# Redistributing the start-up hi/lo weight splits among GpSimd, ScalarE and VectorE, with the semaphores that guard them

A Trainium2 kernel in raw Bass, reviewed for correctness before it was run.

## The reference

~~~python
import numpy as np
import jax
import jax.numpy as jnp
def _softmax(x, axis=-1):
    return jax.nn.softmax(x, axis=axis)
def _gelu(x):
    return jax.nn.gelu(x, approximate=True)
def _silu(x):
    return jax.nn.silu(x)
def _sigmoid(x):
    return jax.nn.sigmoid(x)
def _layernorm(x, axis=-1, eps=1e-05):
    m = jnp.mean(x, axis=axis, keepdims=True)
    v = jnp.var(x, axis=axis, keepdims=True)
    return (x - m) / jnp.sqrt(v + eps)
def _scatter_add(tgt, idx, src, axis=0):
    return tgt.at[idx].add(src)
def _segment_sum(src, seg, n):
    return jax.ops.segment_sum(src, seg, n)
kernel_name = 'mk_adaln_ffn_d1_seqx_r8_79a960'
def setup_inputs(seed: int=0):
    np.random.seed(seed)
    _w = jnp.asarray
    def _rec_inputs():
        import jax
        import jax.numpy as jnp
        _rk = jax.random.key(seed)
        x = -7.109e-05 + 0.9999 * jax.random.normal(jax.random.fold_in(_rk, 1), (64, 32, 512), jnp.float32)
        _lenS = 32 - jax.random.randint(jax.random.fold_in(_rk, 7), (64,), 0, max(1, 32 // 4) + 1, jnp.int32)
        _lenS2 = 32 - jax.random.randint(jax.random.fold_in(_rk, 8), (64,), 0, max(1, 32 // 4) + 1, jnp.int32)
        itok_B_0_15 = jax.random.randint(jax.random.fold_in(_rk, 11), (64,), 0, 16, jnp.int32)
        return (x, itok_B_0_15)
    x, itok_B_0_15 = _rec_inputs()
    def _L0_cond_setup():
        import jax, jax.numpy as jnp
        import numpy as np
        NUM_CONDITIONS = 16
        IN_CH = 32
        OUT_CH = 32
        B = 64
        T = 512
        key = jax.random.key(seed)
        k_x, k_w, k_c = jax.random.split(key, 3)
        x = jax.random.normal(k_x, (B, IN_CH, T), dtype=jnp.float32)
        bound = float(np.sqrt(6.0 / IN_CH))
        weights = jax.random.uniform(k_w, (NUM_CONDITIONS, IN_CH, OUT_CH), dtype=jnp.float32, minval=-bound, maxval=bound)
        condition = jax.random.randint(k_c, (B,), 0, NUM_CONDITIONS, dtype=jnp.int64)
        return {'x': x, 'weights': weights, 'condition': condition}
    _L0_cond_all = _L0_cond_setup()
    _L0_cond_in = {k: v for k, v in _L0_cond_all.items() if k in ('weights',)}
    del _L0_cond_all
    def _L0_ffn_setup():
        import jax, jax.numpy as jnp
        import numpy as np
        N_EXPERTS = 28
        TOP_K = 2
        RANK = 8
        LORA_ALPHA = 16
        SCALING = LORA_ALPHA / RANK
        TEMP = 1.0
        key = jax.random.key(seed)
        ks = jax.random.split(key, 5)
        B, S, D_IN, D_OUT = (4, 256, 512, 512)
        x = jax.random.normal(ks[0], (B, S, D_IN), dtype=jnp.float32)
        base_W = jax.random.normal(ks[1], (D_OUT, D_IN), dtype=jnp.float32) * (1.0 / np.sqrt(D_IN))
        gate_W = jax.random.normal(ks[2], (N_EXPERTS, D_IN), dtype=jnp.float32) * (1.0 / np.sqrt(D_IN))
        lora_A = jax.random.normal(ks[3], (N_EXPERTS, RANK, D_IN), dtype=jnp.float32) * (1.0 / np.sqrt(D_IN))
        lora_B = jax.random.normal(ks[4], (N_EXPERTS, D_OUT, RANK), dtype=jnp.float32) * 0.01
        return {'x': x, 'base_W': base_W, 'gate_W': gate_W, 'lora_A': lora_A, 'lora_B': lora_B}
    _L0_ffn_all = _L0_ffn_setup()
    _L0_ffn_in = {k: v for k, v in _L0_ffn_all.items() if k in ('base_W', 'gate_W', 'lora_A', 'lora_B')}
    del _L0_ffn_all
    return {'x': x, 'itok_B_0_15': itok_B_0_15, 'L0_cond_weights': _L0_cond_in['weights'], 'L0_ffn_base_W': _L0_ffn_in['base_W'], 'L0_ffn_gate_W': _L0_ffn_in['gate_W'], 'L0_ffn_lora_A': _L0_ffn_in['lora_A'], 'L0_ffn_lora_B': _L0_ffn_in['lora_B']}
def reference(x, itok_B_0_15, L0_cond_weights, L0_ffn_base_W, L0_ffn_gate_W, L0_ffn_lora_A, L0_ffn_lora_B):
    import jax
    import jax.numpy as jnp
    def _L0_cond_ref(x, weights, condition):
        import jax, jax.numpy as jnp
        import numpy as np
        NUM_CONDITIONS = 16
        IN_CH = 32
        OUT_CH = 32
        B = 64
        T = 512
        W = weights[condition]
        return jnp.einsum('bct,bcd->bdt', x, W)
    def _L0_ffn_ref(x, base_W, gate_W, lora_A, lora_B):
        import jax, jax.numpy as jnp
        import numpy as np
        N_EXPERTS = 28
        TOP_K = 2
        RANK = 8
        LORA_ALPHA = 16
        SCALING = LORA_ALPHA / RANK
        TEMP = 1.0
        B, S, D_in = x.shape
        xf = x.reshape(B * S, D_in)
        base = xf @ base_W.T
        logits = xf @ gate_W.T
        top_vals, top_idx = jax.lax.top_k(logits, TOP_K)
        top_probs = jax.nn.softmax(top_vals / TEMP, axis=-1)
        N = xf.shape[0]
        gate_full = jnp.zeros((N, N_EXPERTS), dtype=xf.dtype).at[jnp.arange(N)[:, None], top_idx].add(top_probs)
        h = jnp.einsum('nd,erd->ner', xf, lora_A)
        h = h * (gate_full * SCALING)[:, :, None]
        lora_out = jnp.einsum('ner,eor->no', h, lora_B)
        out = base + lora_out
        return out.reshape(B, S, -1)
    x = x + _L0_ffn_ref(_L0_cond_ref(x, L0_cond_weights, itok_B_0_15), L0_ffn_base_W, L0_ffn_gate_W, L0_ffn_lora_A, L0_ffn_lora_B)
    return x
_drawn_inputs = setup_inputs
def setup_inputs(seed=0):
    import zlib
    import numpy as np
    out = dict(_drawn_inputs(seed))
    spreads = {}
    factors = {}
    for name, (base, spread) in spreads.items():
        noise = np.random.default_rng([zlib.crc32(name.encode()), seed]).standard_normal(out[name].shape)
        drawn = base * np.exp(spread * noise) if base else spread * noise
        out[name] = jnp.asarray(drawn.astype(out[name].dtype))
    for name, factor in factors.items():
        out[name] = (out[name] * factor).astype(out[name].dtype)
    return out
~~~

## The kernel before

This version passed the check below.

~~~python
from contextlib import ExitStack
import concourse.bass as bass
from concourse import mybir
F32 = mybir.dt.float32
F32R = mybir.dt.float32r
BF16 = mybir.dt.bfloat16
I32 = mybir.dt.int32
U32 = mybir.dt.uint32
ALU = mybir.AluOpType
ACT = mybir.ActivationFunctionType
P = 128
TOP8 = 8
SCALING = 16 / 8
AHEAD = 4
WARM_UP = 8
def mixed_lora_ffn(nc, x, condition, mix_weights, base_wT, hl_wT, lora_b, out):
    ROWS, T = x.shape
    _, NUM_COND, C = mix_weights.shape
    ER, D_OUT = lora_b.shape
    E = hl_wT.shape[1] - ER
    RANK = ER // E
    HL = ER + E
    BATCHES = P // C
    GROUPS = ROWS // P
    TC = T // P
    EC = 2
    EK = ER // EC
    assert GROUPS % 2 == 0 and T % P == 0 and EK <= P and HL <= 512 and D_OUT <= 512
    x_g = x.rearrange("(g p) t -> g p t", p=P)
    out_g = out.rearrange("(g p) t -> g p t", p=P)
    cond_g = condition.rearrange("(g b) -> g b", b=BATCHES)
    base_v = base_wT.rearrange("(k p) n -> p k n", p=P)
    hl_v = hl_wT.rearrange("(k p) n -> p k n", p=P)
    lora_b_v = lora_b.rearrange("(k p) n -> p k n", p=EK)
    with ExitStack() as ctx:
        def sb(name, shape, dt=F32):
            return ctx.enter_context(nc.sbuf_tensor(name, shape, dt))
        def ps(name, shape):
            return ctx.enter_context(nc.psum_tensor(name, shape, F32))
        def sem(name):
            return ctx.enter_context(nc.semaphore(name))
        x_all = sb("x_all", [P, GROUPS, T])
        mix_w = sb("mix_w", [P, NUM_COND, C])
        x_now = sb("x_now", [P, T])
        blocks = sb("blocks", [P, P])
        y_hi = [sb(f"y_hi{i}", [P, TC, P], F32R) for i in range(2)]
        y_lo = [sb(f"y_lo{i}", [P, TC, P], F32R) for i in range(2)]
        idle = sb("idle", [P, 512], BF16)
        hl_w = sb("hl_w", [P, TC, HL])
        hl_w_hi = sb("hl_w_hi", [P, TC, HL], F32R)
        hl_w_lo = sb("hl_w_lo", [P, TC, HL], F32R)
        base_w = sb("base_w", [P, TC, D_OUT])
        base_w_hi = sb("base_w_hi", [P, TC, D_OUT], F32R)
        base_w_lo = sb("base_w_lo", [P, TC, D_OUT], F32R)
        lb = sb("lb", [P, EC, D_OUT])
        lb_hi = sb("lb_hi", [P, EC, D_OUT], F32R)
        lb_lo = sb("lb_lo", [P, EC, D_OUT], F32R)
        gated = sb("gated", [P, ER])
        gT_hi = sb("gT_hi", [P, EC, P], F32R)
        gT_lo = sb("gT_lo", [P, EC, P], F32R)
        ident = sb("ident", [P, P])
        expert_i = sb("expert_i", [P, E], I32)
        expert = sb("expert", [P, E])
        logit = sb("logit", [P, E])
        top = sb("top", [P, TOP8])
        top_at = sb("top_at", [P, TOP8], U32)
        top_atf = sb("top_atf", [P, 2])
        ratio = sb("ratio", [P, 1])
        halfsum = sb("halfsum", [P, 1])
        norm = sb("norm", [P, 1])
        second = sb("second", [P, E])
        gate = sb("gate", [P, E])
        result = sb("result", [P, 2, D_OUT])
        yT_ps = ps("yT_ps", [P, TC, P])
        hl_ps = ps("hl_ps", [P, 512])
        gT_ps = ps("gT_ps", [P, EC, 256])
        out_ps = [ps(f"out_ps{i}", [P, D_OUT]) for i in range(3)]
        h_ps = hl_ps[:, 0:ER].rearrange("p (e r) -> p e r", r=RANK)
        blocks_zeroed = sem("blocks_zeroed")
        x_loaded = [sem(f"x_loaded{i}") for i in range(2)]
        x_now_loaded = sem("x_now_loaded")
        mix_w_loaded = sem("mix_w_loaded")
        idle_zeroed = sem("idle_zeroed")
        hl_w_loaded = sem("hl_w_loaded")
        base_w_loaded = [sem(f"base_w_loaded{k}") for k in range(TC)]
        lb_loaded = sem("lb_loaded")
        hl_w_hi_ready = sem("hl_w_hi_ready")
        hl_w_lo_ready = sem("hl_w_lo_ready")
        base_w_hi_ready = sem("base_w_hi_ready")
        base_w_lo_ready = sem("base_w_lo_ready")
        lb_hi_ready = sem("lb_hi_ready")
        lb_lo_ready = sem("lb_lo_ready")
        ident_zeroed = sem("ident_zeroed")
        ident_ready = sem("ident_ready")
        expert_i_ready = sem("expert_i_ready")
        expert_ready = sem("expert_ready")
        x_staged = sem("x_staged")
        blocks_placed = sem("blocks_placed")
        mixed = sem("mixed")
        y_hi_ready = sem("y_hi_ready")
        y_lo_ready = sem("y_lo_ready")
        hl_done = sem("hl_done")
        logit_ready = sem("logit_ready")
        top_ready = sem("top_ready")
        top_at_ready = sem("top_at_ready")
        top_atf_ready = sem("top_atf_ready")
        ratio_ready = sem("ratio_ready")
        halfsum_ready = sem("halfsum_ready")
        norm_ready = sem("norm_ready")
        second_ready = sem("second_ready")
        gate_ready = sem("gate_ready")
        gated_ready = sem("gated_ready")
        turned = sem("turned")
        gT_hi_ready = sem("gT_hi_ready")
        gT_lo_ready = sem("gT_lo_ready")
        out_done = sem("out_done")
        result_ready = sem("result_ready")
        stored = [sem(f"stored{i}") for i in range(2)]
        PAIRS = (GROUPS - 2) // 2
        block = ctx.enter_context(nc.Block())
        @block.sync
        def _(sp):
            def load(half, odd):
                g = 2 * half + odd
                if not isinstance(half, int) or half > 0:
                    sp.wait_ge(x_loaded[odd], 16 * half)
                sp.dma_start(x_all[:, bass.ds(g, 1), :].rearrange("p a t -> p (a t)"),
                             x_g[bass.ds(g, 1)].rearrange("a p t -> (a p) t")).then_inc(x_loaded[odd], 16)
            def store(half, odd):
                g = 2 * half + odd
                sp.wait_ge(result_ready, g + 1)
                sp.dma_start(out_g[bass.ds(g, 1)].rearrange("a p t -> (a p) t"),
                             result[:, odd, :]).then_inc(stored[odd], 16)
            sp.dma_start(mix_w[:], mix_weights).then_inc(mix_w_loaded, 16)
            sp.dma_start(hl_w[:], hl_v).then_inc(hl_w_loaded, 16)
            for k in range(TC):
                if k == TC - 1:
                    load(0, 1)
                sp.dma_start(base_w[:, k, :], base_v[:, k, :]).then_inc(base_w_loaded[k], 16)
            sp.dma_start(lb[0:EK], lora_b_v).then_inc(lb_loaded, 16)
            load(0, 0)
            for g in range(2, AHEAD):
                load(g // 2, g % 2)
            with sp.Fori(0, (GROUPS - AHEAD) // 2) as half:
                load(half + AHEAD // 2, 0)
                store(half, 0)
                load(half + AHEAD // 2, 1)
                store(half, 1)
            for g in range(GROUPS - AHEAD, GROUPS - 1):
                store(g // 2, g % 2)
            for n in range(2):
                cols = slice(n * D_OUT // 2, (n + 1) * D_OUT // 2)
                sp.wait_ge(result_ready, GROUPS + n)
                sp.dma_start(out_g[GROUPS - 1][:, cols], result[:, 1, cols]).then_inc(stored[1], 16)
            sp.wait_ge(stored[0], 16 * (GROUPS // 2))
            sp.wait_ge(stored[1], 16 * (GROUPS // 2 + 1))
        @block.gpsimd
        def _(pool):
            pick_regs = [pool.alloc_register(f"pick{b}") for b in range(BATCHES)]
            def place(g):
                pool.load(pick_regs, cond_g[bass.ds(g, 1), :])
                picks = [pool.snap(r, min_val=0, max_val=NUM_COND - 1) for r in pick_regs]
                pool.wait_ge(blocks_zeroed, 1)
                if isinstance(g, int) and g == 0:
                    pool.wait_ge(mix_w_loaded, 16)
                else:
                    pool.wait_ge(mixed, g)
                for b, pick in enumerate(picks):
                    own = slice(b * C, (b + 1) * C)
                    last = nc.gpsimd.tensor_copy(blocks[own, own],
                                                 mix_w[own, bass.ds(pick, 1), :].rearrange("p a d -> p (a d)"))
                last.then_inc(blocks_placed, 1)
            nc.gpsimd.memset(ident[:], 0.0).then_inc(ident_zeroed, 1)
            nc.gpsimd.iota(expert_i[:], pattern=[[1, E]], base=0, channel_multiplier=0).then_inc(expert_i_ready, 1)
            pool.wait_ge(ident_zeroed, 1)
            nc.gpsimd.affine_select(out=ident[:], in_=ident[:], compare_op=ALU.not_equal, fill=1.0, base=0,
                                    pattern=[[-1, P]], channel_multiplier=1).then_inc(ident_ready, 1)
            pool.wait_ge(expert_i_ready, 1)
            nc.gpsimd.tensor_copy(expert[:], expert_i[:]).then_inc(expert_ready, 1)
            pool.wait_ge(ident_ready, 1)
            pool.wait_ge(expert_ready, 1)
            place(0)
            place(1)
            pool.wait_ge(blocks_placed, 2)
            pool.wait_ge(lb_hi_ready, 1)
            nc.gpsimd.tensor_tensor(lb_lo[0:EK], lb[0:EK], lb_hi[0:EK].bitcast(F32), ALU.subtract
                                    ).then_inc(lb_lo_ready, 1)
            pool.wait_ge(lb_lo_ready, 1)
            with pool.Fori(2, GROUPS) as g:
                place(g)
        @block.scalar
        def _(act):
            act.dma_start(x_now[:], x_g[0]).then_inc(x_now_loaded, 16)
            def stage(half, odd):
                g = 2 * half + odd
                act.wait_ge(x_loaded[odd], 16 * (half + 1))
                act.wait_ge(mixed, g)
                nc.scalar.copy(x_now[:], x_all[:, bass.ds(g, 1), :].rearrange("p a t -> p (a t)")
                               ).then_inc(x_staged, 1)
            def mixed_hi(g, odd):
                act.wait_ge(mixed, g + 1)
                if not isinstance(g, int) or g > 1:
                    act.wait_ge(y_lo_ready, g - 1)
                nc.scalar.copy(y_hi[odd][:], yT_ps[:]).then_inc(y_hi_ready, 1)
            def gate_ratio(g):
                act.wait_ge(top_ready, g + 1)
                if not isinstance(g, int) or g > 0:
                    act.wait_ge(gate_ready, g)
                    act.wait_ge(halfsum_ready, g)
                nc.scalar.activation(ratio[:], top[:, 0:1], ACT.Exp, bias=top[:, 1:2], scale=-1.0
                                     ).then_inc(ratio_ready, 1)
                act.wait_ge(top_at_ready, g + 1)
                nc.scalar.copy(top_atf[:], top_at[:, 0:2]).then_inc(top_atf_ready, 1)
            def turned_hi(g):
                act.wait_ge(turned, g + 1)
                if not isinstance(g, int) or g > 0:
                    act.wait_ge(out_done, g)
                    act.wait_ge(gT_lo_ready, g)
                nc.scalar.copy(gT_hi[0:EK], gT_ps[0:EK, :, 0:P]).then_inc(gT_hi_ready, 1)
            def hl_w_split(k):
                nc.scalar.copy(hl_w_hi[:, k, :], hl_w[:, k, :]).then_inc(hl_w_hi_ready, 1)
            act.wait_ge(hl_w_loaded, 16)
            for k in range(TC):
                hl_w_split(k)
            mixed_hi(0, 0)
            for k in range(TC):
                act.wait_ge(base_w_loaded[k], 16)
                nc.scalar.copy(base_w_hi[:, k, :], base_w[:, k, :]).then_inc(base_w_hi_ready, 1)
            stage(0, 1)
            gate_ratio(0)
            mixed_hi(1, 1)
            act.wait_ge(lb_loaded, 16)
            nc.scalar.copy(lb_hi[0:EK], lb[0:EK]).then_inc(lb_hi_ready, 1)
            def pair(half):
                for odd in (0, 1):
                    g = 2 * half + 1 + odd
                    turned_hi(g - 1)
                    stage(half + 1, odd)
                    gate_ratio(g)
                    mixed_hi(g + 1, odd)
            pair(0)
            with act.Fori(1, PAIRS) as half:
                pair(half)
            turned_hi(GROUPS - 2)
            gate_ratio(GROUPS - 1)
            turned_hi(GROUPS - 1)
        @block.vector
        def _(dve):
            nc.vector.memset(idle[:], 0.0).then_inc(idle_zeroed, 1)
            nc.vector.memset(blocks[:], 0.0).then_inc(blocks_zeroed, 1)
            def mixed_lo(g, odd):
                dve.wait_ge(y_hi_ready, g + 1)
                nc.vector.tensor_tensor(y_lo[odd][:], yT_ps[:], y_hi[odd][:].bitcast(F32), ALU.subtract
                                        ).then_inc(y_lo_ready, 1)
            def top_two(g):
                dve.wait_ge(hl_done, g + 1)
                nc.vector.tensor_copy(logit[:], hl_ps[:, ER:HL]).then_inc(logit_ready, 1)
                dve.wait_ge(expert_ready, 1)
                dve.wait_ge(logit_ready, g + 1)
                if not isinstance(g, int) or g > 0:
                    dve.wait_ge(ratio_ready, g)
                nc.vector.max(top[:], logit[:]).then_inc(top_ready, 1)
                dve.wait_ge(expert_ready, 1)
                dve.wait_ge(top_ready, g + 1)
                if not isinstance(g, int) or g > 0:
                    dve.wait_ge(top_atf_ready, g)
                nc.vector.max_index(top_at[:], top[:], logit[:]).then_inc(top_at_ready, 1)
            def gating(g):
                dve.wait_ge(ratio_ready, g + 1)
                nc.vector.tensor_scalar(halfsum[:], ratio[:], 1.0, 1.0 / SCALING, ALU.add, ALU.mult
                                        ).then_inc(halfsum_ready, 1)
                dve.wait_ge(top_atf_ready, g + 1)
                nc.vector.tensor_scalar(second[:], expert[:], top_atf[:, 1:2], ratio[:], ALU.is_equal, ALU.mult
                                        ).then_inc(second_ready, 1)
                dve.wait_ge(halfsum_ready, g + 1)
                nc.vector.reciprocal(norm[:], halfsum[:]).then_inc(norm_ready, 1)
                dve.wait_ge(second_ready, g + 1)
                nc.vector.scalar_tensor_tensor(gate[:], expert[:], top_atf[:, 0:1], second[:],
                                               ALU.is_equal, ALU.add).then_inc(gate_ready, 1)
                dve.wait_ge(norm_ready, g + 1)
                dve.wait_ge(gate_ready, g + 1)
                if not isinstance(g, int) or g > 0:
                    dve.wait_ge(turned, g)
                nc.vector.scalar_tensor_tensor(gated[:].rearrange("p (e r) -> p e r", r=RANK), h_ps, norm[:, 0:1],
                                               gate[:].unsqueeze(2).broadcast_to([P, E, RANK]),
                                               ALU.mult, ALU.mult).then_inc(gated_ready, 1)
            def turned_lo(g):
                dve.wait_ge(gT_hi_ready, g + 1)
                if not isinstance(g, int) or g > 0:
                    dve.wait_ge(out_done, g)
                nc.vector.tensor_tensor(gT_lo[0:EK], gT_ps[0:EK, :, 0:P], gT_hi[0:EK].bitcast(F32), ALU.subtract
                                        ).then_inc(gT_lo_ready, 1)
            def finish(half, odd):
                g = 2 * half + odd
                dve.wait_ge(out_done, g + 1)
                if not isinstance(half, int) or half > 0:
                    dve.wait_ge(stored[odd], 16 * half)
                nc.vector.tensor_tensor(result[:, odd, :], out_ps[odd][:],
                                        x_all[:, bass.ds(g, 1), :].rearrange("p a t -> p (a t)"), ALU.add
                                        ).then_inc(result_ready, 1)
            def finish_part(n):
                dve.wait_ge(out_done, GROUPS + n)
                if n == 0:
                    dve.wait_ge(stored[1], 16 * (GROUPS // 2 - 1))
                cols = slice(n * D_OUT // 2, (n + 1) * D_OUT // 2)
                nc.vector.tensor_tensor(result[:, 1, cols], out_ps[1 + n][:, cols], x_all[:, GROUPS - 1, cols],
                                        ALU.add).then_inc(result_ready, 1)
            def hl_w_split(k):
                dve.wait_ge(hl_w_hi_ready, k + 1)
                nc.vector.tensor_tensor(hl_w_lo[:, k, :], hl_w[:, k, :], hl_w_hi[:, k, :].bitcast(F32),
                                        ALU.subtract).then_inc(hl_w_lo_ready, 1)
            for k in range(TC):
                hl_w_split(k)
            mixed_lo(0, 0)
            for k in range(TC):
                dve.wait_ge(base_w_hi_ready, k + 1)
                nc.vector.tensor_tensor(base_w_lo[:, k, :], base_w[:, k, :], base_w_hi[:, k, :].bitcast(F32),
                                        ALU.subtract).then_inc(base_w_lo_ready, 1)
            top_two(0)
            gating(0)
            mixed_lo(1, 1)
            def pair(half):
                for odd in (0, 1):
                    g = 2 * half + 1 + odd
                    turned_lo(g - 1)
                    top_two(g)
                    gating(g)
                    mixed_lo(g + 1, odd)
                    finish(half, odd)
            pair(0)
            with dve.Fori(1, PAIRS) as half:
                pair(half)
            turned_lo(GROUPS - 2)
            top_two(GROUPS - 1)
            gating(GROUPS - 1)
            turned_lo(GROUPS - 1)
            finish(GROUPS // 2 - 1, 0)
            for n in range(2):
                finish_part(n)
        @block.tensor
        def _(pe):
            def three(dst, hi, lo, w_hi, w_lo, start, stop):
                nc.tensor.matmul(dst, hi, w_hi, start=start, stop=False)
                nc.tensor.matmul(dst, hi, w_lo, start=False, stop=False)
                return nc.tensor.matmul(dst, lo, w_hi, start=False, stop=stop)
            def mix(g):
                if isinstance(g, int) and g == 0:
                    pe.wait_ge(x_now_loaded, 16)
                else:
                    pe.wait_ge(x_staged, g)
                pe.wait_ge(blocks_placed, g + 1)
                if not isinstance(g, int) or g > 0:
                    pe.wait_ge(y_hi_ready, g)
                    pe.wait_ge(y_lo_ready, g)
                for k in range(TC):
                    last = nc.tensor.matmul(yT_ps[:, k, :], x_now[:, k * P:(k + 1) * P], blocks[:],
                                            start=True, stop=True)
                last.then_inc(mixed, 1)
            def project(g, odd):
                pe.wait_ge(y_hi_ready, g + 1)
                if not isinstance(g, int) or g > 0:
                    pe.wait_ge(gated_ready, g)
                for k in range(TC):
                    if isinstance(g, int) and g == 0:
                        pe.wait_ge(hl_w_hi_ready, k + 1)
                    nc.tensor.matmul(hl_ps[:, 0:HL], y_hi[odd][:, k, :], hl_w_hi[:, k, :], start=(k == 0),
                                     stop=False)
                    if isinstance(g, int) and g == 0:
                        pe.wait_ge(hl_w_lo_ready, k + 1)
                    nc.tensor.matmul(hl_ps[:, 0:HL], y_hi[odd][:, k, :], hl_w_lo[:, k, :], start=False, stop=False)
                pe.wait_ge(y_lo_ready, g + 1)
                for k in range(TC):
                    last = nc.tensor.matmul(hl_ps[:, 0:HL], y_lo[odd][:, k, :], hl_w_hi[:, k, :], start=False,
                                            stop=(k == TC - 1))
                last.then_inc(hl_done, 1)
            def base(g, odd, k0, k1, bank=None, cols=slice(0, D_OUT)):
                bank = odd if bank is None else bank
                if k0 == 0 and bank == odd and (not isinstance(g, int) or g > 1):
                    pe.wait_ge(result_ready, g - 1)
                for k in range(k0, k1):
                    if isinstance(g, int) and g == 0:
                        pe.wait_ge(base_w_hi_ready, k + 1)
                        pe.wait_ge(base_w_lo_ready, k + 1)
                    three(out_ps[bank][:, cols], y_hi[odd][:, k, :], y_lo[odd][:, k, :], base_w_hi[:, k, cols],
                          base_w_lo[:, k, cols], start=(k == 0), stop=False)
            def turn(g):
                if isinstance(g, int) and g == 0:
                    pe.wait_ge(ident_ready, 1)
                pe.wait_ge(gated_ready, g + 1)
                if not isinstance(g, int) or g > 0:
                    pe.wait_ge(gT_hi_ready, g)
                    pe.wait_ge(gT_lo_ready, g)
                for h in range(EC):
                    last = nc.tensor.transpose(gT_ps[0:EK, h, 0:P], gated[:, h * EK:(h + 1) * EK], ident[:])
                last.then_inc(turned, 1)
            def lora(g, bank, cols=slice(0, D_OUT)):
                if isinstance(g, int) and g == 0:
                    pe.wait_ge(lb_hi_ready, 1)
                    pe.wait_ge(lb_lo_ready, 1)
                pe.wait_ge(gT_hi_ready, g + 1)
                pe.wait_ge(gT_lo_ready, g + 1)
                for h in range(EC):
                    last = three(out_ps[bank][:, cols], gT_hi[0:EK, h, :], gT_lo[0:EK, h, :], lb_hi[0:EK, h, cols],
                                 lb_lo[0:EK, h, cols], start=False, stop=(h == EC - 1))
                last.then_inc(out_done, 1)
            pe.wait_ge(idle_zeroed, 1)
            for _ in range(WARM_UP):
                nc.tensor.matmul(gT_ps[:].rearrange("p a b -> p (a b)"), idle[:, 0:P], idle[:], start=True, stop=True)
            mix(0)
            project(0, 0)
            base(0, 0, 0, TC - 1)
            mix(1)
            base(0, 0, TC - 1, TC)
            def pair(half):
                for odd in (0, 1):
                    g = 2 * half + 1 + odd
                    turn(g - 1)
                    project(g, 1 - odd)
                    base(g, 1 - odd, 0, TC)
                    mix(g + 1)
                    lora(g - 1, odd)
            pair(0)
            with pe.Fori(1, PAIRS) as half:
                pair(half)
            last_g = GROUPS - 1
            left, right = slice(0, D_OUT // 2), slice(D_OUT // 2, D_OUT)
            turn(last_g - 1)
            project(last_g, 1)
            base(last_g, 1, 0, TC, cols=left)
            lora(last_g - 1, 0)
            turn(last_g)
            base(last_g, 1, 0, TC, bank=2, cols=right)
            lora(last_g, 1, left)
            lora(last_g, 2, right)
def kernel(x, itok_B_0_15, L0_cond_weights, L0_ffn_base_W, L0_ffn_gate_W, L0_ffn_lora_A, L0_ffn_lora_B):
    import numpy as np
    import concourse.bacc as bacc
    from concourse.bass_utils import run_bass_kernel_spmd
    B, C, T = x.shape
    E, R, _ = L0_ffn_lora_A.shape
    D_OUT = L0_ffn_base_W.shape[0]
    lora_aT = np.asarray(L0_ffn_lora_A).reshape(E * R, T).T
    arrays = {
        "x": np.ascontiguousarray(np.asarray(x).reshape(B * C, T)),
        "condition": np.ascontiguousarray(itok_B_0_15),
        "mix_weights": np.tile(np.asarray(L0_cond_weights).transpose(1, 0, 2), (P // C, 1, 1)),
        "base_wT": np.ascontiguousarray(np.asarray(L0_ffn_base_W).T),
        "hl_wT": np.ascontiguousarray(np.concatenate([lora_aT, np.asarray(L0_ffn_gate_W).T], axis=1)),
        "lora_b": np.ascontiguousarray(np.asarray(L0_ffn_lora_B).transpose(0, 2, 1).reshape(E * R, D_OUT)),
    }
    nc = bacc.Bacc("TRN2", target_bir_lowering=False, num_devices=1)
    args = [nc.dram_tensor(name, a.shape, mybir.dt.from_np(a.dtype), kind="ExternalInput").ap()
            for name, a in arrays.items()]
    out = nc.dram_tensor("out", (B * C, D_OUT), F32, kind="ExternalOutput").ap()
    mixed_lora_ffn(nc, *args, out)
    r = run_bass_kernel_spmd(nc, [arrays], core_ids=[0])
    return r.results[0]["out"].reshape(B, C, D_OUT)
~~~

## The change

The change shortens the prologue before the first output group. GpSimd takes the low-part split of the last base-weight chunk in place of the `lb_lo` split. VectorE takes `lb_lo`, which is not needed until the first `lora`. ScalarE rounds the first mixed group before the last `hl_w` chunk, so the first projection can begin sooner. A new semaphore, `base_w_last_lo_ready`, tells TensorE when the chunk computed on GpSimd is ready.

~~~diff
--- before.py
+++ after.py
@@ -87,8 +87,9 @@
         hl_w_hi_ready = sem("hl_w_hi_ready")
         hl_w_lo_ready = sem("hl_w_lo_ready")
         base_w_hi_ready = sem("base_w_hi_ready")
         base_w_lo_ready = sem("base_w_lo_ready")
+        base_w_last_lo_ready = sem("base_w_last_lo_ready")
         lb_hi_ready = sem("lb_hi_ready")
         lb_lo_ready = sem("lb_lo_ready")
         ident_zeroed = sem("ident_zeroed")
         ident_ready = sem("ident_ready")
@@ -181,12 +182,13 @@
             pool.wait_ge(expert_ready, 1)
             place(0)
             place(1)
             pool.wait_ge(blocks_placed, 2)
-            pool.wait_ge(lb_hi_ready, 1)
-            nc.gpsimd.tensor_tensor(lb_lo[0:EK], lb[0:EK], lb_hi[0:EK].bitcast(F32), ALU.subtract
-                                    ).then_inc(lb_lo_ready, 1)
-            pool.wait_ge(lb_lo_ready, 1)
+            pool.wait_ge(base_w_hi_ready, TC)
+            nc.gpsimd.tensor_tensor(base_w_lo[:, TC - 1, :], base_w[:, TC - 1, :],
+                                    base_w_hi[:, TC - 1, :].bitcast(F32), ALU.subtract
+                                    ).then_inc(base_w_last_lo_ready, 1)
+            pool.wait_ge(base_w_last_lo_ready, 1)
             with pool.Fori(2, GROUPS) as g:
                 place(g)
         @block.scalar
         def _(act):
@@ -219,11 +221,12 @@
                 nc.scalar.copy(gT_hi[0:EK], gT_ps[0:EK, :, 0:P]).then_inc(gT_hi_ready, 1)
             def hl_w_split(k):
                 nc.scalar.copy(hl_w_hi[:, k, :], hl_w[:, k, :]).then_inc(hl_w_hi_ready, 1)
             act.wait_ge(hl_w_loaded, 16)
-            for k in range(TC):
+            for k in range(TC - 1):
                 hl_w_split(k)
             mixed_hi(0, 0)
+            hl_w_split(TC - 1)
             for k in range(TC):
                 act.wait_ge(base_w_loaded[k], 16)
                 nc.scalar.copy(base_w_hi[:, k, :], base_w[:, k, :]).then_inc(base_w_hi_ready, 1)
             stage(0, 1)
@@ -311,15 +314,18 @@
                                         ALU.subtract).then_inc(hl_w_lo_ready, 1)
             for k in range(TC):
                 hl_w_split(k)
             mixed_lo(0, 0)
-            for k in range(TC):
+            for k in range(TC - 1):
                 dve.wait_ge(base_w_hi_ready, k + 1)
                 nc.vector.tensor_tensor(base_w_lo[:, k, :], base_w[:, k, :], base_w_hi[:, k, :].bitcast(F32),
                                         ALU.subtract).then_inc(base_w_lo_ready, 1)
             top_two(0)
             gating(0)
             mixed_lo(1, 1)
+            dve.wait_ge(lb_hi_ready, 1)
+            nc.vector.tensor_tensor(lb_lo[0:EK], lb[0:EK], lb_hi[0:EK].bitcast(F32), ALU.subtract
+                                    ).then_inc(lb_lo_ready, 1)
             def pair(half):
                 for odd in (0, 1):
                     g = 2 * half + 1 + odd
                     turned_lo(g - 1)
@@ -379,9 +385,12 @@
                     pe.wait_ge(result_ready, g - 1)
                 for k in range(k0, k1):
                     if isinstance(g, int) and g == 0:
                         pe.wait_ge(base_w_hi_ready, k + 1)
-                        pe.wait_ge(base_w_lo_ready, k + 1)
+                        if k < TC - 1:
+                            pe.wait_ge(base_w_lo_ready, k + 1)
+                        else:
+                            pe.wait_ge(base_w_last_lo_ready, 1)
                     three(out_ps[bank][:, cols], y_hi[odd][:, k, :], y_lo[odd][:, k, :], base_w_hi[:, k, cols],
                           base_w_lo[:, k, cols], start=(k == 0), stop=False)
             def turn(g):
                 if isinstance(g, int) and g == 0:
~~~

## The check

The check is the build for the chip, then a run in the instruction-level simulator with its race detector on. The run must end, and the outputs must be finite and agree with the reference within bounds. The ways it can end:

A. it passes
B. a data race: two accesses to the same memory (SBUF, PSUM or DRAM) that nothing orders, a PSUM bank conflict among them
C. a semaphore race: a wait that different increments can meet, or an increment or clear that is not ordered with a wait and can change what the wait sees
D. deadlock or hang: instructions wait on each other for ever, whether the build finds the cycle, the simulator stops, or the run times out
E. NaN or inf turns up in an output or on the way
F. wrong values: finite, but they differ from the reference by more than the check allows
G. a read of memory that was never written or still holds another tile's data, or an access out of bounds
H. the build refuses the kernel: no space, an operand or instruction that the hardware rules do not allow, or a check of the builder such as low-precision accumulation
I. the chip stops the program with an error

## The review, before the run

Sizes: GROUPS = 16, TC = 4, ER = 224, HL = 252, EK = 112, EC = 2. The loop bodies are unchanged. Only the prologue moves, so the risks are a missing edge for a moved producer, a wrong count, or a new wait cycle.

**`base_w_lo`, two writers.** VectorE writes chunks 0 to 2 and raises `base_w_lo_ready` to 3. GpSimd writes chunk 3 and raises `base_w_last_lo_ready` to 1. The byte ranges are disjoint. TensorE reads chunk k at group 0 after `base_w_lo_ready >= k+1` for k = 0, 1, 2, and after `pe.wait_ge(base_w_last_lo_ready, 1)` for k = 3. No wait asks for the fourth increment that no longer exists. Later groups read behind those waits on the same TensorE queue. The chunks are never rewritten.

**GpSimd's inputs.** It reads `base_w[:, 3]` and `base_w_hi[:, 3]` after `pool.wait_ge(base_w_hi_ready, TC)`. Only ScalarE raises that semaphore. Its fourth increment follows `act.wait_ge(base_w_loaded[k], 16)` for k = 3, so the DMA is ordered transitively.

**`lb_lo`.** VectorE waits `lb_hi_ready >= 1`, which ScalarE raises after `lb_loaded`. TensorE waits on both `lb_hi_ready` and `lb_lo_ready` in `lora(0, ...)`. `lb_lo_ready` still has exactly one increment, now from VectorE. No later VectorE instruction reads or writes `lb_lo`, so no wait by VectorE on its own result is needed.

**`hl_w` chunk 3.** It is now rounded after `mixed_hi(0, 0)`. `hl_w_hi_ready` still counts 1 to 4 in chunk order. VectorE waits k+1 for each chunk, and so does TensorE. `y_hi[0]` is being written for the first time, so the earlier `mixed_hi` overwrites nothing.

**Deadlock, the place deserving the least trust.**
- `mix(0)` needs only `x_now_loaded` and `blocks_placed >= 1`, so `mixed` reaches 1.
- ScalarE then passes `mixed_hi(0, 0)`, `hl_w` chunk 3 and all four base splits without needing VectorE or GpSimd.
- VectorE's wait for `hl_w_hi_ready >= 4` now sits behind `mixed_hi(0, 0)`, which waits only on `mixed >= 1`. There is no cycle.
- GpSimd passes `place(1)` on `mixed >= 1`, then `base_w_hi_ready >= 4`, then computes chunk 3.
- TensorE runs `base(0, 0, 0, 3)`, then `mix(1)` on `x_staged >= 1` and `blocks_placed >= 2`, then chunk 3. `mix(1)` does not need the GpSimd split.
- VectorE's new wait for `lb_hi_ready` needs ScalarE past `mixed_hi(1, 1)`, hence `mixed >= 2`, hence `mix(1)`. That needs `y_lo_ready >= 1`, raised earlier by VectorE. ScalarE's `gate_ratio(0)` needs `top_two(0)`, also earlier on VectorE.
- `lb_loaded` comes from a sync DMA issued before any store wait.

**Lost implicit edges.** GpSimd no longer waits on `lb_hi_ready`, but each `place(g)` in the loop waits `mixed >= g` before rewriting `blocks`. It still waits for its own split before the loop. VectorE no longer waits for `base_w_hi_ready` 4, and nothing after depended on it: `top_two` and `gating` wait on `hl_done`, `expert_ready`, `ratio_ready` and `top_atf_ready`.

**PSUM.** No access moved between PSUM readers. `mixed_lo` still follows `y_hi_ready`, and `mix(1)` still waits on both y semaphores. The open accumulation in `out_ps[0]` around `mix(1)` existed before and uses another tensor.

**Build rules.** GpSimd's new operands are all SBUF, as the Trainium skill's PSUM page requires. An F32R-output subtract with a bitcast operand already ran on GpSimd for `lb_lo`, and the same form ran on VectorE. VectorE's two inputs, `lb[0:EK]` and `lb_hi[0:EK]`, start at partition 0, so the different-quadrant hazard on the skill's VectorE page does not arise. The semaphore total is about 46, under the 256 on the core, of which some are reserved.

**Numerics and initialisation.** The same subtractions run on other engines. Rows 0:EK of `lb` and all of `base_w` are loaded before use. Gate logits use only the `hl_w` splits, whose values do not change.

Chances: A 95%, B 1.5%, C 0.5%, D 1%, E 0.3%, F 0.7%, G 0.3%, H 0.6%, I 0.1%.

Forecast: A.

## The result

The version passed the check.

## Which parts matter

Each of these was run through the same check:

- the change without its part at lines 185 to 188 (from `pool.wait_ge(lb_hi_ready, 1)`) of the kernel before: failed with a data race ("RaceCondition: Single-core race (core 0) / WRITE(lb_lo) without proper synchronization with prior op WRITE(lb_lo) which is DVE instruction #20, but this WRITE is only synchronized with DVE instructions through #13. / Prior Instruction I-492 : DVE TensorTensor wait:S[lb_hi_ready]>=1 out=[dt.float32r@lb_lo_set:[[1024, 112], [1, 1024]]] in=[dt.float32@lb_set:[[1024, 112], [1, 1024]], dt.float32@lb_hi_set:[[1024, 112], [1, 1024]]] op=AluOpType.subtract  update:S[lb_lo_ready]++1")
- the change without its part at lines 322 to 322 (from `def pair(half):`) of the kernel before: deadlocked ("DeadlockException: Deadlock detected! / simulate(): machine quiescent with 6 timeline(s) still parked — deadlock: /   core 0 I-1048: parked on SemWait { wait: SyncWait { sync_type: semaphore, id: 143, ant_name: Some("result_ready"), wait_mode: sem_ge_reg, wait_value: None, wait_reg: Some("SP_tmp_90") }, receive_overhead_ns: 0 }")
- the change without its part at lines 383 to 383 (from `pe.wait_ge(base_w_lo_ready, k + 1)`) of the kernel before: deadlocked ("DeadlockException: Deadlock detected! / simulate(): machine quiescent with 14 timeline(s) still parked — deadlock: /   core 0 I-1050: parked on SemWait { wait: SyncWait { sync_type: semaphore, id: 143, ant_name: Some("result_ready"), wait_mode: sem_ge_reg, wait_value: None, wait_reg: Some("SP_tmp_90") }, receive_overhead_ns: 0 }")

## Why

The change moves two start-up jobs between engines and reorders a third on ScalarE. Each new writer has its own counter, and every wait asks for a count that still exists.

**Last base chunk, on GpSimd.** VectorE's loop now stops at `range(TC - 1)`, so with TC = 4 `base_w_lo_ready` ends at 3. TensorE follows suit: `if k < TC - 1:` keeps the old wait, and chunk 3 takes `pe.wait_ge(base_w_last_lo_ready, 1)`.

The run without the wait change deadlocked. There TensorE reaches chunk 3 in `base(0, 0, TC - 1, TC)`, after `mix(1)`, and asks `base_w_lo_ready` for a fourth increment that VectorE no longer makes. Its `turn(0)` and first `lora` come later in its code. VectorE therefore stops in `turned_lo(0)`, since `gT_hi_ready` needs `turned`, and never reaches `finish(0, 0)`, while the sync engine's loop waits on `result_ready`. That last wait is the one the message prints; it is the end of the chain and not its root.

GpSimd's inputs are ordered by `pool.wait_ge(base_w_hi_ready, TC)`. The fourth increment comes from ScalarE after the DMA wait for chunk 3. A threshold of 3 would leave the read of `base_w_hi[:, 3]` unordered with its write (not run). Sharing `base_w_lo_ready` between the two engines would let GpSimd's increment stand in for one of VectorE's (not run).

**`lb_lo`, on VectorE.** The job must leave GpSimd and arrive on VectorE together.

- With GpSimd's old block kept, both engines wrote `lb_lo` after the same `lb_hi_ready >= 1`, and the detector reported a race. That run also had no increment of `base_w_last_lo_ready`, because the new GpSimd block was left out with the same part. The numbers in the message fit the code. VectorE's data instructions before `lb_lo` are two memsets, four `hl_w` splits, `mixed_lo(0, 0)`, three base splits, three in `top_two(0)`, five in `gating(0)` and `mixed_lo(1, 1)`. That is 19, so `lb_lo` is #20. Number 13 is `max_index`, which ScalarE waits for through `top_at_ready` in `gate_ratio(0)` before it writes `lb_hi`. GpSimd's wait on `lb_hi_ready` therefore covers VectorE only that far.
- With VectorE's new block left out, nobody raises `lb_lo_ready`. TensorE stops in `lora(0, 0)`, inside `pair(0)`. `out_done` stays 0, VectorE stops in `finish(0, 0)`, and the sync engine again waits on `result_ready`.

**The position of VectorE's new wait.** `dve.wait_ge(lb_hi_ready, 1)` stands after `mixed_lo(1, 1)`. ScalarE's `lb_hi` copy follows `gate_ratio(0)` and `mixed_hi(1, 1)`. The first needs `top_two(0)`, and the second needs `mix(1)`, which needs `y_lo_ready >= 1`. VectorE runs `top_two(0)` and raises `y_lo_ready` to 1 earlier in its code. Placed before `top_two(0)`, the wait would close a cycle: ScalarE would wait for `top_ready` while VectorE waited for `lb_hi_ready` (not run).

**ScalarE's reorder.** `mixed_hi(0, 0)` before the last `hl_w` chunk needs only `mixed >= 1`. `mix(0)` is TensorE's first real work after the warm-up and needs nothing from that chunk. `hl_w_hi_ready` still rises in chunk order.

**Not settled.** No run of the change is shown without the reorder or with VectorE's loop kept at four chunks. GpSimd's wait on its own `base_w_last_lo_ready` was not tested; no later GpSimd instruction touches `base_w_lo`. Whether the prologue became shorter is not shown.

## On a chip

The pass leaves timing open: by the Trainium skill's SBUF page, a VectorE instruction with two SBUF inputs contends with a GpSimd instruction that reads SBUF. The moved subtract may therefore stall against VectorE's work or hold it up. No chip run or timing is shown.

## The review in hindsight

The review was right. The deciding step was the count: "No wait asks for the fourth increment that no longer exists", with "`lb_lo_ready` still has exactly one increment, now from VectorE". The three part-left-out runs broke balances of this kind: a fourth increment that is missing, an `lb_lo` with two writers, and an `lb_lo_ready` with no increment. Its trace of VectorE's new wait back through `mixed_hi(1, 1)`, `mix(1)` and `gate_ratio(0)` ruled out the cycle that a different placement could have made.

One sentence is true but narrow. "No access moved between PSUM readers" passes over ScalarE's read of `yT_ps`, which did move ahead of the last `hl_w` chunk. What keeps it safe is the wait on `mixed` in `mixed_hi` and what the review cites next: VectorE's read still follows `y_hi_ready`, and `mix(1)` waits on both y semaphores.

## What to carry to other kernels

When a job moves from one engine to another, check at least four things together: the old writer is gone, the new writer is present, its semaphore reaches the count, and every consumer's threshold matches the new split. Here an old writer left in place gave a write-write race, and a missing increment gave a deadlock. The deadlock message named a wait far downstream, so follow the chain back in code order to its root, here an increment that nobody makes.
